# A change to a kernel

A Trainium2 kernel in raw Bass. Each change is traced through the code before it is run; then its result is given, and at the end why.

## The inputs

From the reference program:

~~~python
kernel_name = 'mk_xattn_seq_d2_seqx_r4_96f1b7'
~~~

The reference program's inputs, by name, type and shape:

~~~text
x: float32 [8, 256, 256]
ctx_1024: float32 [8, 256, 256]
L0_xattn_mmha_wq: float32 [256, 256]
L0_xattn_mmha_wq_b: float32 [256]
L0_xattn_mmha_wk: float32 [256, 256]
L0_xattn_mmha_wk_b: float32 [256]
L0_xattn_mmha_wv: float32 [256, 256]
L0_xattn_mmha_wv_b: float32 [256]
L0_xattn_mmha_wo: float32 [256, 256]
L0_xattn_mmha_wo_b: float32 [256]
L0_xattn_mha_wq: float32 [256, 256]
L0_xattn_mha_wq_b: float32 [256]
L0_xattn_mha_wk: float32 [256, 256]
L0_xattn_mha_wk_b: float32 [256]
L0_xattn_mha_wv: float32 [256, 256]
L0_xattn_mha_wv_b: float32 [256]
L0_xattn_mha_wo: float32 [256, 256]
L0_xattn_mha_wo_b: float32 [256]
L0_xattn_ln1_g: float32 [256]
L0_xattn_ln1_b: float32 [256]
L0_xattn_ln2_g: float32 [256]
L0_xattn_ln2_b: float32 [256]
L0_xattn_ln3_g: float32 [256]
L0_xattn_ln3_b: float32 [256]
L0_xattn_ffn_w1: float32 [256, 1024]
L0_xattn_ffn_b1: float32 [1024]
L0_xattn_ffn_w2: float32 [1024, 256]
L0_xattn_ffn_b2: float32 [256]
L1_xattn_sa_wq: float32 [256, 256]
L1_xattn_sa_bq: float32 [256]
L1_xattn_sa_wk: float32 [256, 256]
L1_xattn_sa_bk: float32 [256]
L1_xattn_sa_wv: float32 [256, 256]
L1_xattn_sa_bv: float32 [256]
L1_xattn_sa_wo: float32 [256, 256]
L1_xattn_sa_bo: float32 [256]
L1_xattn_ca_wq: float32 [256, 256]
L1_xattn_ca_bq: float32 [256]
L1_xattn_ca_wk: float32 [256, 256]
L1_xattn_ca_bk: float32 [256]
L1_xattn_ca_wv: float32 [256, 256]
L1_xattn_ca_bv: float32 [256]
L1_xattn_ca_wo: float32 [256, 256]
L1_xattn_ca_bo: float32 [256]
L1_xattn_ln1_g: float32 [256]
L1_xattn_ln1_b: float32 [256]
L1_xattn_ln2_g: float32 [256]
L1_xattn_ln2_b: float32 [256]
L1_xattn_ln3_g: float32 [256]
L1_xattn_ln3_b: float32 [256]
L1_xattn_router_w: float32 [256, 8]
L1_xattn_router_b: float32 [8]
L1_xattn_e_w1: float32 [8, 256, 1024]
L1_xattn_e_b1: float32 [8, 1024]
L1_xattn_e_w2: float32 [8, 1024, 256]
L1_xattn_e_b2: float32 [8, 256]
~~~

## The kernel

This version passes the check below. Parts that the changes do not touch are left out, as marked.

~~~python
from contextlib import ExitStack
import numpy as np
import concourse.bass as bass
from concourse import mybir
F32 = mybir.dt.float32
F32R = mybir.dt.float32r
BF16 = mybir.dt.bfloat16
U32 = mybir.dt.uint32
I32 = mybir.dt.int32
ALU = mybir.AluOpType
ACT = mybir.ActivationFunctionType
AX_X = mybir.AxisListType.X
P = 128
B, S, D = 8, 256, 256
H, DK = 16, 16
FF, E = 1024, 8
TILES = S // P
KC = D // P
FC = FF // P
HPC = H // KC
LANES = 4
TURNS = B // LANES
CALLS = 4
NCALL = CALLS * LANES
ALL_TILES = B * TILES
# ... lines 26 to 28 left out
GROUP = 256
GT = GROUP // P
TOP = 2
REGION = 2 * B * S
EXPERT_TILES = REGION // GROUP
SLOT_TILES = (TOP * B * S + E * (GROUP - 1)) // GROUP
assert SLOT_TILES % 2 == 1
PAIRS = SLOT_TILES // 2
PLACES = SLOT_TILES + 2
# ... lines 38 to 40 left out
LAG = {"scalar": {"ctx": 1, "T": 0.5, "q": 1, "k": 1, "v": 1, "out_T": 0.5, "up": 0.7, "head": 0.3, "shift": 0.5, "final_T": 0.5},
       "vector": {"max": 0.5, "q": 1.7, "k": 1.7, "wo": 1.2, "down": 2, "turn": 0.5, "out": 0.6, "ln": 1.3, "apply": 3, "router": 0.5},
       "gpsimd": {"T": 1, "ln": 1.4},
       "sync": {"ctx": 2, "q": 2, "k": 2, "shift": 1, "store": 1}}
MAX_PACE = 0.75
CAUSAL = (True, False, True, False)
def plan_slot(s):
    steps = []
    if 0 <= s - 3 < NCALL:
        c, lane = divmod(s - 3, LANES)
        steps += [(0.9, "weigh", lane, (c, 3)), (1.3, "out", lane, (c, 1)), (2.5, "turn", lane, c), (3.5, "out_T", lane, c), (5, "wo", lane, c)]
        if c == 1:
            steps += [(5.5, "ln", lane, FFN), (5.5, "apply", lane, FFN), (9.2, "T", lane, FFN)]
            steps += [(10.2 + j, "up", lane, j) for j in range(FC // 2)]
# ... lines 55 to 73 left out
    if 0 <= s - 1 < NCALL:
        c, lane = divmod(s - 1, LANES)
        steps += [(MAX_PACE * h, "max", lane, (c, h)) for h in range(H)]
        steps += [(MAX_PACE * H + 1.4, "shift", lane, c)]
# ... lines 78 to 93 left out
USES = {"ctx": 1, "T": 1, "q": 1, "k": 1, "v": 1, "shift": 1, "turn": 2, "out_T": 1, "wo": 1, "up": 1, "down": 1, "final_T": 1, "router": 1, "rank": 1}
# ... lines 95 to 102 left out
def build(nc, t, out):
    with ExitStack() as ctx:
        def sb(name, shape, dt=F32):
            return ctx.enter_context(nc.sbuf_tensor(name, shape, dt))
        x_rows = nc.dram_tensor("x_rows", [B, S, D], F32).ap()
        slots_x = nc.dram_tensor("slots_x", [X_TILES * GROUP, D], F32).ap()
# ... lines 109 to 117 left out
def attention_part(nc, t, x_rows, slots_x, zeros, ident, minus_half, eps, top, slot_of, next_slot):
    with ExitStack() as ctx:
        def sb(name, shape, dt=F32):
            return ctx.enter_context(nc.sbuf_tensor(name, shape, dt))
        def ring(n, name, shape, dt=F32):
# ... lines 123 to 125 left out
        def sem(name):
            return ctx.enter_context(nc.semaphore(name))
        wq = [sb(f"wq{c}", [P, KC, D]) for c in range(CALLS)]
        wk = [sb(f"wk{c}", [P, KC, D]) for c in range(CALLS)]
        wv = [sb(f"wv{c}", [P, KC, D]) for c in range(CALLS)]
        wo = [sb(f"wo{c}", [P, KC, D]) for c in range(CALLS)]
        w1 = sb("w1", [P, KC, FF])
        w2 = sb("w2", [P, FC, D])
        bq = sb("bq", [P, CALLS, KC])
        bk = sb("bk", [P, CALLS, KC])
        b1 = sb("b1", [P, FC])
        bv = sb("bv", [P, CALLS, KC])
        bo = sb("bo", [P, CALLS, D])
        b2 = sb("b2", [P, D])
# ... lines 140 to 143 left out
        gain = {k: sb(f"gain_{k}", [P, D]) for k in post}
        shift = {k: sb(f"shift_{k}", [P, D]) for k in post}
# ... lines 146 to 148 left out
        x = ring(LANES, "x", [P, TILES, D])
# ... lines 150 to 153 left out
        ctx_in = ring(2, "ctx_in", [P, TILES, D])
        h = ring(2, "h", [P, TILES, D])
# ... lines 156 to 161 left out
        before = sb("before", [P, P], BF16)
# ... lines 163 to 177 left out
        o = sb("o", [P, TILES, D])
        oT = sb("oT", [P, KC, S])
        hidden = sb("hidden", [P, FC, S])
# ... lines 181 to 184 left out
        centred = sb("centred", [P, TILES, D])
# ... lines 186 to 199 left out
        work_full = sem("work_full")
# ... lines 201 to 232 left out
        stored = sem("stored")
        def nth(it, kind, lane, arg):
# ... lines 235 to 263 left out
        def _(sp):
            def rows_of(src, it, lane):
                return src.rearrange("b (t p) d -> p (b t) d", p=P)[:, bass.ds((it * LANES + lane) * TILES, TILES), :]
# ... lines 267 to 278 left out
            for w, name in ((w1, "L0_xattn_ffn_w1"), (w2, "L0_xattn_ffn_w2")):
                sp.dma_start(w[:], t[name].rearrange("(k p) n -> p k n", p=P)).then_inc(loaded_ffn, 16)
            sp.wait_ge(consts, 1)
            sp.dma_start(slots_x[E * REGION:E * REGION + GROUP, :].rearrange("(g p) d -> p g d", p=P), zeros[:].unsqueeze(1).to_broadcast([P, GT, D])).then_inc(zeroed, 16)
            def stack_q(it, lane, c):
                buf = (c * LANES + lane) % 3
                sp.wait_ge(q_hi_ready, nth(it, "q", lane, c))
                for half in range(KC):
                    for row in (0, 2 * DK):
                        at = half * 64 + row
                        sp.dma_start(q_stack[buf][at:at + DK].bitcast(F32), q_hi[:, half, :].bitcast(F32)).then_inc(stacked[buf], 16)
                rows = q_stack[buf][3 * DK:3 * DK + 65:64].bitcast(F32)
                sp.dma_start(rows, zeros[0:2].unsqueeze(1).to_broadcast([2, HPC, S])).then_inc(stacked[buf], 16)
                sp.wait_ge(q_lo_ready, nth(it, "q", lane, c))
                for half in range(KC):
                    at = half * 64 + DK
                    sp.dma_start(q_stack[buf][at:at + DK].bitcast(F32), q_lo[:, half, :].bitcast(F32)).then_inc(stacked[buf], 16)
            def stack_k(it, lane, c):
                buf = (c * LANES + lane) % 3
                sp.wait_ge(k_hi_ready, nth(it, "k", lane, c))
                for half in range(KC):
                    for row in (0, DK):
                        at = half * 64 + row
                        sp.dma_start(k_stack[buf][at:at + DK].bitcast(F32), k_hi[:, half, :].bitcast(F32)).then_inc(stacked[buf], 16)
                sp.wait_ge(k_lo_ready, nth(it, "k", lane, c))
                for half in range(KC):
                    at = half * 64 + 2 * DK
                    sp.dma_start(k_stack[buf][at:at + DK].bitcast(F32), k_lo[:, half, :].bitcast(F32)).then_inc(stacked[buf], 16)
            def stack_shift(it, lane, c):
                sp.wait_ge(shift_T_ready, nth(it, "shift", lane, c))
                buf = (c * LANES + lane) % 3
                rows = q_stack[buf][3 * DK:3 * DK + 65:64].bitcast(F32)
                sp.dma_start(rows, neg_max_T[:].bitcast(F32)).then_inc(shift_stacked[buf], 16)
            def next_context(it, lane, _):
                sp.wait_ge(ctx_T_ready, nth(it, "ctx", lane, 0))
                if lane < 2:
                    load_context(it, lane + 2)
                else:
                    load_context((it + 1) % TURNS, lane - 2)
            def store(it, lane, _):
                sp.wait_ge(work_full, filled(it, "final_T", lane, FINAL))
                sp.dma_start(rows_of(x_rows, it, lane), x[lane][:]).then_inc(stored, 16)
            def load(it, lane, when):
                if when == "late":
                    sp.wait_ge(x_free[lane - 2], it + FREE_AT_FIRST)
                    load_x(it, lane)
                else:
                    sp.wait_ge(scattered[lane], SCATTER * (it + 1))
                    load_x((it + 1) % TURNS, lane)
# ... lines 328 to 333 stand in the diff
                sp.wait_ge(scattered[lane], SCATTER * TURNS)
            for i in range(2):
                sp.wait_ge(ctx_loaded[i], 16 * (2 * TURNS + 1))
        @block.gpsimd
        def _(pool):
            pool.memset(ident[:], 0.0)
            pool.memset(minus_half[:], -0.5)
            pool.memset(eps[:], EPS)
            pool.memset(mask_qk[:], 0.0)
            pool.memset(mask_kq[:], 0.0)
            pool.memset(ident_b[:], 0.0)
            pool.memset(zeros[:], 0.0)
            pool.memset(ones[:], 1.0)
            pool.iota(iota_e[:], pattern=[[1, E]], base=0, channel_multiplier=0, allow_small_or_imprecise_dtypes=True)
            pool.iota(next_slot[:], pattern=[[REGION, E]], base=0, channel_multiplier=0, allow_small_or_imprecise_dtypes=True)
            for buf in v:
                pool.memset(buf[:], 1.0)
            pool.memset(k_stack[2][:].bitcast(F32), 1.0)
            pool.memset(q_stack[2][:].bitcast(F32), 0.0)
            pool.drain()
            for m in (ident, ident_b):
                pool.affine_select(out=m[:], in_=m[:], compare_op=ALU.not_equal, fill=1.0, base=0, pattern=[[-1, P]], channel_multiplier=1)
            pool.affine_select(out=before[:], in_=ones[:], compare_op=ALU.is_gt, fill=0.0, base=0, pattern=[[1, P]], channel_multiplier=-1)
            pool.affine_select(out=mask_qk[:], in_=mask_qk[:], compare_op=ALU.is_ge, fill=MASKED, base=0, pattern=[[-1, P]], channel_multiplier=1)
            pool.affine_select(out=mask_kq[:], in_=mask_kq[:], compare_op=ALU.is_ge, fill=MASKED, base=0, pattern=[[1, P]], channel_multiplier=-1)
            pool.drain()
            pool.sem_inc(consts, 1)
            def inverse_root(it, lane, stage):
                pool.wait_ge(var_ready, nth(it, "ln", lane, stage))
                pool.tensor_tensor(var_eps[:], mean_var[:, :, 1], eps[:], ALU.add)
                pool.drain()
                pool.tensor_tensor(rstd[:], var_eps[:], minus_half[:], ALU.pow).then_inc(rstd_ready, 1)
            pool.wait_ge(loaded_rows, 16 * FIRST_ROWS)
            def add_bias(it, lane, stage):
                if stage == 1 and lane == 0:
                    pool.wait_ge(loaded_rest, 16 * REST_ROWS)
                pool.wait_ge(work_full, filled(it, "T", lane, stage))
                row = b2[:] if stage == FFN else bo[:, stage, :]
                pool.tensor_tensor(x[lane][:], x[lane][:], row.unsqueeze(1).to_broadcast([P, TILES, D]), ALU.add).then_inc(x_biased, 1)
            def scatter(it, lane, stage):
                pool.wait_ge(slots_ready, nth(it, "rank", lane, stage))
                pool.sem_inc(gate, 1)
                for i in range(TILES):
                    for j in range(TOP):
                        pool.indirect_dma_start(slots_x, bass.IndirectOffsetOnAxis(ap=slots[lane][:, j, i:i + 1], axis=0), x[lane][:, i, :], None).then_inc(scattered[lane], 16)
            def free_x(it, lane, _):
                pool.wait_ge(scattered[lane], SCATTER * (it + 1))
# ... lines 381 to 384 left out
        def _(pe):
# ... lines 386 to 400 left out
            def rows_T(it, lane, stage):
# ... lines 402 to 404 left out
                else:
                    pe.wait_ge(h_ready, nth(it, "ln", lane, stage))
# ... lines 407 to 414 left out
            def project_q(it, lane, c):
                pe.wait_ge(reordered, c + 1)
                pe.wait_ge(hT_ready, nth(it, "T", lane, c))
                project(it, "q", lane, c, wq, hT[lane % 2])
            def project_k(it, lane, c):
                if not CAUSAL[c]:
                    pe.wait_ge(ctx_T_ready, nth(it, "ctx", lane, 0))
                project(it, "k", lane, c, wk, hT[lane % 2] if CAUSAL[c] else cT[lane])
            def project_rows(it, kind, lane, arg, w, src, chunks):
                dst = take(it, kind, lane, arg)
                for i in range(TILES):
                    for k in range(chunks):
                        last = pe.matmul(dst[:, i * D:(i + 1) * D], src[:, k, i * P:(i + 1) * P], w[:, k, :], start=(k == 0), stop=(k == chunks - 1))
# ... lines 428 to 445 left out
            def shift_T(it, lane, c):
# ... lines 447 to 449 left out
                dst = take(it, "shift", lane, c)
# ... lines 451 to 468 left out
            def weigh_values(it, lane, arg):
# ... lines 470 to 472 left out
                if g == 0:
                    pe.wait_ge(v_ready, nth(it, "v", lane, c))
# ... lines 475 to 493 left out
            def out_T(it, lane, c):
                pe.wait_ge(o_ready, nth(it, "turn", lane, c))
                transpose_rows(take(it, "out_T", lane, c), o).then_inc(work_full, 1)
            def out_project(it, lane, c):
                pe.wait_ge(oT_ready, nth(it, "out_T", lane, c))
                project_rows(it, "wo", lane, c, wo[c], oT, KC)
            def final_T(it, lane, stage):
                pe.wait_ge(h_ready, nth(it, "ln", lane, stage))
                transpose_rows(take(it, "final_T", lane, stage), x[lane]).then_inc(work_full, 1)
            def router(it, lane, stage):
                pe.wait_ge(final_T_ready, nth(it, "final_T", lane, stage))
# ... lines 505 to 509 left out
            def rank(it, lane, stage):
                pe.wait_ge(both_ready, nth(it, "router", lane, stage))
# ... lines 512 to 514 left out
            def up(it, lane, j):
                if j == 0:
                    pe.wait_ge(loaded_ffn, 16 * 2)
                    pe.wait_ge(hT_ready, nth(it, "T", lane, FFN))
# ... lines 519 to 524 left out
            def down(it, lane, _):
                pe.wait_ge(hidden_ready, nth(it, "up", lane, FC // 2 - 1))
                project_rows(it, "down", lane, FFN, w2, hidden, FC)
            with pe.Fori(0, TURNS) as it:
                run(it, {"ctx": ctx_T, "T": rows_T, "q": project_q, "k": project_k, "v": project_v, "max": scores_for_max,
                             "shift": shift_T, "head": scores, "weigh": weigh_values, "turn": turn, "out_T": out_T, "wo": out_project, "up": up, "down": down,
                         "final_T": final_T, "router": router, "rank": rank}, {})
        @block.scalar
        def _(act):
            def load_biases(c, done):
# ... lines 535 to 540 left out
                act.dma_start(bo[:, c, :], t[biases[c].format("o")].partition_broadcast(P)).then_inc(done, 16)
# ... lines 542 to 551 left out
            for k, name in post.items():
                act.dma_start(gain[k][:], t[name + "_g"].partition_broadcast(P)).then_inc(loaded_rest, 16)
                act.dma_start(shift[k][:], t[name + "_b"].partition_broadcast(P)).then_inc(loaded_rest, 16)
            with nc.allow_non_contiguous_dma(reason="1024 biases"):
                act.dma_start(b1[:], t["L0_xattn_ffn_b1"].rearrange("(f p) -> p f", p=P)).then_inc(loaded_rest, 16)
            act.dma_start(b2[:], t["L0_xattn_ffn_b2"].partition_broadcast(P)).then_inc(loaded_rest, 16)
            act.dma_start(router_w[:], t["L1_xattn_router_w"].rearrange("(k p) n -> p k n", p=P)).then_inc(loaded_rest, 16)
            act.dma_start(router_b[:], t["L1_xattn_router_b"].partition_broadcast(P)).then_inc(loaded_rest, 16)
# ... lines 560 to 590 left out
            def shift_T(it, lane, c):
                act.wait_ge(work_full, filled(it, "shift", lane, c))
                act.activation(neg_max_T[:], bank("shift", lane, c)[0:H, 0:S], ACT.Copy).then_inc(shift_T_ready, 1)
                act.drain()
                act.sem_inc(freed("shift", lane, c), 1)
# ... lines 596 to 607 left out
            def up(it, lane, j):
                act.wait_ge(work_full, filled(it, "up", lane, j))
                for m in range(2):
                    f = 2 * j + m
                    act.activation(hidden[:, f, :], bank("up", lane, j)[:, m * S:(m + 1) * S], ACT.Relu, bias=b1[:, f:f + 1])
                act.drain()
                act.sem_inc(freed("up", lane, j), 1)
# ... lines 615 to 623 left out
            with act.Fori(0, TURNS) as it:
                run(it, {"ctx": ctx_T, "v": values, "T": rows_T, "q": hi_part("q", q_hi, bq, q_hi_ready), "k": hi_part("k", k_hi, bk, k_hi_ready),
                              "shift": shift_T, "head": exps, "out_T": out_T, "up": up, "final_T": final_T}, LAG["scalar"])
        @block.vector
        def _(dve):
# ... lines 629 to 654 left out
            def apply_norm(it, lane, stage):
                src = x[lane]
                if stage in post:
                    for i in range(TILES):
                        dve.scalar_tensor_tensor(out=centred[:, i, :], in0=src[:, i, :], scalar=mean_var[:, i, 0:1], in1=gain[stage][:], op0=ALU.subtract, op1=ALU.mult)
                    dve.drain()
                dve.wait_ge(rstd_ready, nth(it, "ln", lane, stage))
                for i in range(TILES):
                    if stage in post:
                        last = dve.scalar_tensor_tensor(out=src[:, i, :], in0=centred[:, i, :], scalar=rstd[:, i:i + 1], in1=shift[stage][:], op0=ALU.mult, op1=ALU.add)
                    else:
                        last = dve.tensor_scalar(h[lane % 2][:, i, :], src[:, i, :], mean_var[:, i, 0:1], rstd[:, i:i + 1], ALU.subtract, ALU.mult)
                last.then_inc(h_ready, 1)
                dve.drain()
            def lo_part(kind, hi, dst, bias, hi_ready, ready):
                def step(it, lane, c):
                    if c == 1 and lane == 0:
                        dve.wait_ge(loaded_rest, 16 * REST_ROWS)
                    dve.wait_ge(hi_ready, nth(it, kind, lane, c))
                    for half in range(KC):
                        dve.scalar_tensor_tensor(out=dst[:, half, :], in0=bank(kind, lane, c)[:, half * S:(half + 1) * S], scalar=bias[:, c, half:half + 1],
                                                 in1=hi[:, half, :].bitcast(F32), op0=ALU.add, op1=ALU.subtract)
# ... lines 677 to 706 left out
            def residual(it, kind, lane, arg, stage):
                dve.wait_ge(work_full, filled(it, kind, lane, arg))
                dve.wait_ge(x_biased, nth(it, "T", lane, stage))
# ... lines 710 to 712 left out
            def choose(it, lane, stage):
# ... lines 714 to 722 left out
                dve.tensor_copy(top[:, bass.ds((it * LANES + lane) * TILES, TILES), :], ordered[:])
# ... lines 724 to 731 left out
            def give_slots(it, lane, stage):
# ... lines 733 to 747 left out
                dve.tensor_copy(slot_of[:, :, bass.ds((it * LANES + lane) * TILES, TILES)], slot_f[:])
            with dve.Fori(0, TURNS) as it:
                run(it, {"ln": norm, "apply": apply_norm, "q": lo_part("q", q_hi, q_lo, bq, q_hi_ready, q_lo_ready), "k": lo_part("k", k_hi, k_lo, bk, k_hi_ready, k_lo_ready),
                              "max": row_max, "out": copy_out, "turn": normalise,
                              "wo": lambda it, lane, c: residual(it, "wo", lane, c, c),
                              "down": lambda it, lane, _: residual(it, "down", lane, FFN, FFN),
                          "router": choose, "rank": give_slots}, LAG["vector"])
def count_residuals():
    place, n = {}, 0
    for _, kind, lane, arg in STEPS:
        if kind in ("wo", "down"):
            place[kind, lane, arg] = n
            n += 1
    return place
X_PLACE = count_residuals()
def moe_part(nc, t, out, x_rows, slots_x, zeros, ident, minus_half, top, slot_of, next_slot):
    with ExitStack() as ctx:
        def sb(name, shape, dt=F32):
            return ctx.enter_context(nc.sbuf_tensor(name, shape, dt))
        def two(name, shape, dt=F32):
            return [sb(f"{name}{i}", shape, dt) for i in range(2)]
        def sem(name):
            return ctx.enter_context(nc.semaphore(name))
        x_all = sb("x_all", [P, ALL_TILES, D])
        b1 = sb("e_b1", [P, E, FC])
        gain = sb("ln3_gain", [P, D])
        shift = sb("ln3_shift", [P, D])
        iota_e = sb("iota_e", [P, E])
        iota_s = sb("iota_s", [P, PLACES])
        counts = sb("counts", [P, E])
        free_slot = sb("free_slot", [P, E], I32)
        tiles_i = sb("tiles_i", [P, E], I32)
        tiles_f = sb("tiles_f", [P, E])
        ends = [sb(f"ends{i}", [P, E]) for i in range(2)]
        past = sb("past", [P, PLACES, E])
        tiles_past = sb("tiles_past", [P, PLACES, E])
        passed = sb("passed", [P, PLACES])
        start = sb("start", [P, PLACES])
        source_f = sb("source_f", [P, PLACES])
        tile_expert = sb("tile_expert", [P, PLACES], I32)
        tile_source = sb("tile_source", [P, PLACES], I32)
        picks = TOP * ALL_TILES
        gap = sb("gap", [P, ALL_TILES, E])
        total = sb("total", [P, ALL_TILES])
        ratio = sb("ratio", [P, ALL_TILES])
        share = sb("share", [P, ALL_TILES, TOP])
        picked_f = sb("picked_f", [P, picks])
        expert_i = sb("expert_i", [P, picks], U32)
        expert_f = sb("expert_f", [P, picks])
        moved = sb("moved", [P, E])
# ... lines 798 to 804 stand in the diff
        b2_e = two("e_b2_", [P, D])
        rows = two("rows", [P, GT, D])
        rows_hi, rows_lo = two("rows_hi", [P, KC, GROUP], F32R), two("rows_lo", [P, KC, GROUP], F32R)
        hidden = sb("e_hidden", [P, FC, GROUP])
        hidden_hi, hidden_lo = two("e_hidden_hi", [P, FC, GROUP], F32R), two("e_hidden_lo", [P, FC, GROUP], F32R)
        result = two("result", [P, GT, D])
        GOT = 4
        got = [sb(f"got{i}", [P, TOP, TILES, D]) for i in range(GOT)]
        stats = sb("e_stats", [P, TILES, 6])
        mean_var = sb("e_mean_var", [P, TILES, 2])
        var_eps = sb("e_var_eps", [P, TILES])
        rstd = sb("e_rstd", [P, TILES])
        centred = sb("centred_e", [P, TILES, D])
        y = two("e_y", [P, TILES, D])
        bank = [ctx.enter_context(nc.psum_tensor(f"moe{i}", [P, 512], F32)) for i in range(8)]
        up_bank, down_bank, turn_bank = bank[0:4], bank[4:6], bank[6:8]
        slots_y = nc.dram_tensor("slots_y", [SLOT_TILES * GROUP, D], F32).ap()
# ... lines 822 to 828 stand in the diff
        tails_zeroed = sem("tails_zeroed")
        gaps, exps = sem("gaps"), sem("exps")
# ... lines 831 to 837 stand in the diff
        w1_lo_ready = sem("w1_lo_ready")
        w2_hi_ready = sem("w2_hi_ready")
        w2_lo_ready = sem("w2_lo_ready")
        rows_T_full = sem("rows_T_full")
        rows_hi_ready = sem("rows_hi_ready")
        rows_lo_ready = sem("rows_lo_ready")
        up_full = sem("up_full")
        hidden_ready = sem("e_hidden_ready")
        hidden_hi_ready = sem("hidden_hi_ready")
        hidden_lo_ready = sem("hidden_lo_ready")
        b1_ready = sem("e_b1_ready")
        down_full = sem("down_full")
        result_ready = sem("result_ready")
        written = [sem(f"written{i}") for i in range(2)]
        gathered = [sem(f"gathered{b}") for b in range(B)]
        summed = sem("summed")
# ... lines 854 to 867 stand in the diff
                return sp.value_load(tile_expert[0:1, bass.ds(s, 1)], min_val=0, max_val=E - 1)
            def source(s):
# ... lines 870 to 877 stand in the diff
                sp.dma_start(rows[i][:], x_tiles[:, bass.ds(at * GT, GT), :]).then_inc(rows_loaded[i], 16)
            def write(s, i):
                sp.wait_ge(result_ready, s + 1)
                sp.dma_start(y_tiles[:, bass.ds(s * GT, GT), :], result[i][:]).then_inc(written[i], 16)
# ... lines 882 to 905 stand in the diff
                for i in (1, 0):
# ... lines 907 to 920 stand in the diff
                sp.wait_ge(rows_loaded[i], 16 * (PAIRS + 2 - i))
            out_rows = out.rearrange("b (t p) d -> p (b t) d", p=P)
            for b in range(B):
                sp.wait_ge(y_ready, b + 1)
                sp.dma_start(out_rows[:, b * TILES:(b + 1) * TILES, :], y[b % 2][:]).then_inc(y_out[b % 2], 16)
            for i in range(2):
                sp.wait_ge(y_out[i], 16 * (B // 2))
        @block.gpsimd
        def _(pool):
            pool.iota(iota_e[:], pattern=[[1, E]], base=0, channel_multiplier=0, allow_small_or_imprecise_dtypes=True)
# ... lines 931 to 947 stand in the diff
            def inverse_root(b):
                pool.wait_ge(var_ready, b + 1)
                pool.tensor_tensor(rstd[:], var_eps[:], minus_half[:], ALU.pow).then_inc(rstd_ready, 1)
            for b in range(B):
                if b >= GOT:
                    pool.wait_ge(summed, b - GOT + 1)
                for m in range(TILES):
                    for j in range(TOP):
                        at = j * ALL_TILES + b * TILES + m
                        pool.indirect_dma_start(got[b % GOT][:, j, m, :], None, slots_y, bass.IndirectOffsetOnAxis(ap=result_slot[:, at:at + 1], axis=0)).then_inc(gathered[b], 16)
                if b >= 1:
                    inverse_root(b - 1)
            inverse_root(B - 1)
        @block.tensor
        def _(pe):
            def turn(n, i, nth):
                pe.wait_ge(rows_loaded[i], 16 * nth)
                for k in range(KC):
                    for m in range(GT):
                        last = pe.transpose(turn_bank[i][:, k * GROUP + m * P:k * GROUP + (m + 1) * P], rows[i][:, m, k * P:(k + 1) * P], ident[:])
                last.then_inc(rows_T_full, 1)
            def pair_products(dst, lhs, rhs, first, end):
                for m, (a, b) in enumerate(((0, 0), (1, 0), (0, 1))):
                    last = pe.matmul(dst, lhs[a], rhs[b], start=first and m == 0, stop=end and m == 2)
                return last
            def up(n, i):
                pe.wait_ge(rows_lo_ready, n + 1)
                for q in range(QUARTERS):
                    pe.wait_ge(w1_lo_ready, n * QUARTERS + q + 1)
                    if not isinstance(n, int):
                        pe.wait_ge(hidden_ready, (n - 1) * QUARTERS + q + 1)
                    for m in range(2):
                        f = 2 * q + m
                        for k in range(KC):
                            last = pair_products(up_bank[q][:, m * GROUP:(m + 1) * GROUP], [w[i][:, k, f * P:(f + 1) * P] for w in (w1_hi, w1_lo)],
                                                 [r[i][:, k, :] for r in (rows_hi, rows_lo)], k == 0, k == KC - 1)
                    last.then_inc(up_full, 1)
            def down(n, i):
                for m in range(GT):
                    for f in range(FC):
                        if m == 0 and f % 2 == 0:
                            pe.wait_ge(w2_lo_ready, n * QUARTERS + f // 2 + 1)
                            pe.wait_ge(hidden_lo_ready, n * QUARTERS + f // 2 + 1)
                        last = pair_products(down_bank[i][:, m * D:(m + 1) * D], [h[i][:, f, m * P:(m + 1) * P] for h in (hidden_hi, hidden_lo)],
                                             [w[i][:, f, :] for w in (w2_hi, w2_lo)], f == 0, f == FC - 1)
                last.then_inc(down_full, 1)
            turn(0, 0, 1)
            up(0, 0)
            turn(1, 1, 1)
            with pe.Fori(0, PAIRS) as j:
# ... lines 998 to 1004 left out
        def _(act):
            def first_high(i, nth, q):
                if q == 0:
                    act.wait_ge(w1_loaded[i], 16 * nth)
# ... lines 1009 to 1013 left out
            def step(n, i, nth):
                act.wait_ge(b1_ready, n + 1)
                for q in range(QUARTERS):
                    first_high(1 - i, nth, q)
                    if not isinstance(n, int):
                        act.wait_ge(hidden_lo_ready, (n - 1) * QUARTERS + q + 1)
                    act.wait_ge(up_full, n * QUARTERS + q + 1)
# ... lines 1021 to 1028 left out
            for e in range(E):
                at = act.value_load(free_slot[0:1, e:e + 1], min_val=0, max_val=E * REGION - GROUP)
                act.dma_start(slots_x[bass.ds(at, GROUP), :].rearrange("(g p) d -> p g d", p=P), zeros[:].unsqueeze(1).to_broadcast([P, GT, D])).then_inc(tails_zeroed, 16)
            act.wait_ge(gaps, 1)
            act.activation(gap[:].rearrange("p t e -> p (t e)"), gap[:].rearrange("p t e -> p (t e)"), ACT.Exp).then_inc(exps, 1)
            for q in range(QUARTERS):
                first_high(0, 1, q)
            act.wait_ge(gaps, 2)
            act.activation(ratio[:], ratio[:], ACT.Exp).then_inc(exps, 1)
            rows_high(0, 0)
            step(0, 0, 1)
            with act.Fori(0, PAIRS) as j:
                for i in (1, 0):
                    step(j * 2 + 2 - i, i, j + 2)
        @block.vector
        def _(dve):
            def then(_):
                dve.drain()
            wide = [P, ALL_TILES, E]
            then(dve.tensor_copy(free_slot[:], next_slot[:]))
            dve.sem_inc(counted, 1)
            dve.tensor_tensor(gap[:], top[:], top[:, :, 0:1].to_broadcast(wide), ALU.subtract).then_inc(gaps, 1)
            dve.wait_ge(made, 1)
            then(dve.scalar_tensor_tensor(out=counts[:], in0=iota_e[:], scalar=-float(REGION), in1=next_slot[:], op0=ALU.mult, op1=ALU.add))
            then(dve.tensor_scalar(tiles_i[:], counts[:], float(GROUP - 1), None, ALU.add))
            then(dve.tensor_scalar(tiles_i[:], tiles_i[:], GROUP.bit_length() - 1, None, ALU.logical_shift_right))
            dve.tensor_copy(tiles_f[:], tiles_i[:])
            then(dve.tensor_copy(ends[0][:], tiles_i[:]))
            at = 0
            for step in (1, 2, 4):
                dve.tensor_copy(ends[1 - at][:, 0:step], ends[at][:, 0:step])
                then(dve.tensor_tensor(ends[1 - at][:, step:], ends[at][:, step:], ends[at][:, :-step], ALU.add))
                at = 1 - at
            end = ends[at]
            then(dve.tensor_tensor(past[:], end[:].unsqueeze(1).to_broadcast([P, PLACES, E]), iota_s[:].unsqueeze(2).to_broadcast([P, PLACES, E]), ALU.is_le))
            dve.tensor_tensor(tiles_past[:], past[:], tiles_f[:].unsqueeze(1).to_broadcast([P, PLACES, E]), ALU.mult)
            then(dve.tensor_reduce(passed[:], past[:], AX_X, ALU.add))
            dve.tensor_reduce(start[:], tiles_past[:], AX_X, ALU.add)
            dve.tensor_scalar(tile_expert[:], passed[:], float(E - 1), None, ALU.min)
            then(dve.scalar_tensor_tensor(out=source_f[:], in0=passed[:], scalar=float(EXPERT_TILES), in1=iota_s[:], op0=ALU.mult, op1=ALU.add))
            then(dve.tensor_tensor(source_f[:], source_f[:], start[:], ALU.subtract))
            then(dve.tensor_scalar(tile_source[:], source_f[:], float(E * EXPERT_TILES), None, ALU.min))
            dve.sem_inc(tiles_known, 1)
            def fetch_bias(s, i):
                e = dve.value_load(tile_expert[0:1, bass.ds(s, 1)], min_val=0, max_val=E - 1)
                dve.tensor_copy(b1_e[i][:].unsqueeze(1), b1[:, bass.ds(e, 1), :]).then_inc(b1_ready, 1)
            def first_low(s, i, q):
                dve.wait_ge(w1_hi_ready, s * QUARTERS + q + 1)
                cols = slice(q * 2 * P, (q + 1) * 2 * P)
# ... lines 1078 to 1084 stand in the diff
            def hidden_low(n, i, q):
                dve.wait_ge(hidden_hi_ready, n * QUARTERS + q + 1)
                dve.tensor_tensor(hidden_lo[i][:, 2 * q:2 * q + 2, :], hidden[:, 2 * q:2 * q + 2, :], hidden_hi[i][:, 2 * q:2 * q + 2, :].bitcast(F32), ALU.subtract).then_inc(hidden_lo_ready, 1)
            def add_bias(n, i, nth):
                dve.wait_ge(b2_loaded[i], 16 * nth)
                dve.wait_ge(written[i], 16 * nth)
                dve.wait_ge(down_full, n + 1)
                dve.tensor_tensor(result[i][:], down_bank[i][:].rearrange("p (g d) -> p g d", g=GT), b2_e[i][:].unsqueeze(1).to_broadcast([P, GT, D]), ALU.add).then_inc(result_ready, 1)
            def shares():
                dve.wait_ge(exps, 1)
                then(dve.tensor_reduce(total[:], gap[:], AX_X, ALU.add))
                then(dve.reciprocal(total[:], total[:]))
                then(dve.tensor_tensor(gap[:, :, 0:TOP], gap[:, :, 0:TOP], total[:].unsqueeze(2).to_broadcast([P, ALL_TILES, TOP]), ALU.mult))
                dve.tensor_tensor(ratio[:], gap[:, :, 1], gap[:, :, 0], ALU.subtract).then_inc(gaps, 1)
                dve.wait_ge(exps, 2)
                then(dve.tensor_scalar(total[:], ratio[:], 1.0, None, ALU.add))
                then(dve.reciprocal(share[:, :, 0], total[:]))
                then(dve.tensor_tensor(share[:, :, 1], ratio[:], share[:, :, 0], ALU.mult))
            def result_places():
                dve.tensor_copy(picked_f[:], slot_of[:].rearrange("p j t -> p (j t)"))
                then(dve.tensor_scalar(expert_i[:], slot_of[:].rearrange("p j t -> p (j t)"), REGION.bit_length() - 1, None, ALU.logical_shift_right))
                dve.tensor_copy(expert_f[:], expert_i[:])
                then(dve.tensor_tensor(moved[:], end[:], tiles_f[:], ALU.subtract))
                then(dve.scalar_tensor_tensor(out=moved[:], in0=iota_e[:], scalar=-float(EXPERT_TILES), in1=moved[:], op0=ALU.mult, op1=ALU.add))
                shape = [P, picks, E]
                then(dve.tensor_tensor(is_expert[:], expert_f[:].unsqueeze(2).to_broadcast(shape), iota_e[:].unsqueeze(1).to_broadcast(shape), ALU.is_equal))
                then(dve.tensor_tensor(is_expert[:], is_expert[:], moved[:].unsqueeze(1).to_broadcast(shape), ALU.mult))
                then(dve.tensor_reduce(expert_f[:], is_expert[:], AX_X, ALU.add))
                then(dve.scalar_tensor_tensor(out=result_slot[:], in0=expert_f[:], scalar=float(GROUP), in1=picked_f[:], op0=ALU.mult, op1=ALU.add))
                dve.sem_inc(results_known, 1)
            def step(n, i):
                fetch_bias(n + 1, 1 - i)
                for q in range(QUARTERS):
                    first_low(n + 1, 1 - i, q)
                    hidden_low(n, i, q)
                rows_low(n + 1, 1 - i)
                for q in range(QUARTERS):
# ... lines 1122 to 1128 stand in the diff
            shares()
            rows_low(0, 0)
            step(0, 0)
            result_places()
            with dve.Fori(0, PAIRS) as j:
                for i in (1, 0):
                    n = j * 2 + 2 - i
# ... lines 1136 to 1142 stand in the diff
                dve.wait_ge(gathered[b], 16 * TOP * TILES)
                for j in range(TOP):
                    for m in rows_b:
                        last = dve.scalar_tensor_tensor(out=x_all[:, m, :], in0=got[b % GOT][:, j, m - b * TILES, :], scalar=share[:, m, j:j + 1], in1=x_all[:, m, :], op0=ALU.mult, op1=ALU.add)
                    if j == TOP - 1:
                        last.then_inc(summed, 1)
                    then(last)
                for m in rows_b:
                    last = dve.bn_stats(stats[:, m - b * TILES, :], x_all[:, m, :])
                then(last)
                for m in range(TILES):
                    last = dve.bn_aggr(mean_var[:, m, :], stats[:, m, :])
                then(last)
                dve.tensor_scalar(var_eps[:], mean_var[:, :, 1], EPS, None, ALU.add).then_inc(var_ready, 1)
                for m in rows_b:
                    last = dve.scalar_tensor_tensor(out=centred[:, m - b * TILES, :], in0=x_all[:, m, :], scalar=mean_var[:, m - b * TILES, 0:1], in1=gain[:], op0=ALU.subtract, op1=ALU.mult)
                then(last)
                dve.wait_ge(rstd_ready, b + 1)
                if b >= 2:
                    dve.wait_ge(y_out[b % 2], 16 * (b // 2))
                for m in range(TILES):
                    last = dve.scalar_tensor_tensor(out=y[b % 2][:, m, :], in0=centred[:, m, :], scalar=rstd[:, m:m + 1], in1=shift[:], op0=ALU.mult, op1=ALU.add)
                last.then_inc(y_ready, 1)
                then(last)
_OUT = ((B, S, D), "float32")
def kernel(**inputs):
    from concourse import bacc
    from concourse.bass_utils import run_bass_kernel_spmd
    nc = bacc.Bacc("TRN2", target_bir_lowering=False, num_devices=1)
    arrays, tensors = {}, {}
    for name, value in inputs.items():
        a = np.ascontiguousarray(value)
        arrays[f"in_{name}"] = a
        tensors[name] = nc.dram_tensor(f"in_{name}", a.shape, mybir.dt.from_np(a.dtype), kind="ExternalInput").ap()
    out = nc.dram_tensor("out_0", _OUT[0], F32, kind="ExternalOutput").ap()
    build(nc, tensors, out)
    r = run_bass_kernel_spmd(nc, [arrays], core_ids=[0])
    return r.results[0]["out_0"]
~~~

## The check

Each version is built for the chip and then run in the instruction-level simulator with its race detector on. The run must end, and the outputs must be finite and agree with the reference within bounds. A version can fail by a data race, a semaphore race, a deadlock, NaN or inf, wrong values, a read of memory that it has not written, or a refusal by the build. The simulator fills memory that was never written with NaN and refuses most reads of bytes that still belong to an earlier tile.

## Change 1, to the kernel above

~~~diff
--- before.py
+++ after.py
@@ -328,6 +328,7 @@
             with sp.Fori(0, TURNS) as it:
                 run(it, {"ctx": next_context, "q": stack_q, "k": stack_k, "shift": stack_shift, "store": store, "load": load}, LAG["sync"])
             sp.wait_ge(zeroed, 16)
+            sp.wait_ge(stored, 16 * B)
             for lane in (0, 1):
                 sp.wait_ge(x_in[lane], 16 * (TURNS + 1))
             for lane in range(LANES):
@@ -798,7 +799,7 @@
         is_expert = sb("is_expert", [P, picks, E])
         result_slot = sb("result_slot", [P, picks], U32)
         w1 = two("e_w1", [P, KC, FF])
-        w2 = sb("e_w2", [P, FC, D])
+        w2 = two("e_w2", [P, FC, D])
         w1_hi, w1_lo = two("e_w1_hi", [P, KC, FF], F32R), two("e_w1_lo", [P, KC, FF], F32R)
         w2_hi, w2_lo = two("e_w2_hi", [P, FC, D], F32R), two("e_w2_lo", [P, FC, D], F32R)
         b1_e = two("e_b1_", [P, FC])
@@ -822,7 +823,8 @@
         x_tiles = slots_x.rearrange("(s g p) d -> p (s g) d", p=P, g=GT)
         y_tiles = slots_y.rearrange("(s g p) d -> p (s g) d", p=P, g=GT)
         gate = sem("gate")
-        small = sem("small_loaded")
+        b1_loaded = sem("b1_loaded")
+        norm_loaded = sem("norm_loaded")
         x_loaded = sem("x_loaded")
         made = sem("made")
         counted = sem("counted")
@@ -831,7 +833,7 @@
         tiles_known = sem("tiles_known")
         results_known = sem("results_known")
         w1_loaded = [sem(f"w1_loaded{i}") for i in range(2)]
-        w2_loaded = sem("w2_loaded")
+        w2_loaded = [sem(f"w2_loaded{i}") for i in range(2)]
         b2_loaded = [sem(f"b2_loaded{i}") for i in range(2)]
         rows_loaded = [sem(f"rows_loaded{i}") for i in range(2)]
         w1_hi_ready = sem("w1_hi_ready")
@@ -854,14 +856,13 @@
         var_ready, rstd_ready = sem("e_var_ready"), sem("e_rstd_ready")
         y_ready = sem("y_ready")
         y_out = [sem(f"y_out{i}") for i in range(2)]
-        SMALL_LOADS = 3
         QUARTERS = FC // 2
         last_tile = SLOT_TILES - 1
         block = ctx.enter_context(nc.Block())
         @block.sync
         def _(sp):
             with nc.allow_non_contiguous_dma(reason="biases"):
-                sp.dma_start(b1[:], t["L1_xattn_e_b1"].rearrange("e (f p) -> p e f", p=P)).then_inc(small, 16)
+                sp.dma_start(b1[:], t["L1_xattn_e_b1"].rearrange("e (f p) -> p e f", p=P)).then_inc(b1_loaded, 16)
             w1_rows = t["L1_xattn_e_w1"].rearrange("e (k p) n -> p (e k) n", p=P)
             w2_rows = t["L1_xattn_e_w2"].rearrange("e (k p) n -> p (e k) n", p=P)
             def expert(s):
@@ -870,8 +871,8 @@
                 return sp.value_load(tile_source[0:1, bass.ds(s, 1)], min_val=0, max_val=E * EXPERT_TILES)
             def fetch_first(e, i):
                 sp.dma_start(w1[i][:], w1_rows[:, bass.ds(e * KC, KC), :]).then_inc(w1_loaded[i], 16)
-            def fetch_second(e):
-                sp.dma_start(w2[:], w2_rows[:, bass.ds(e * FC, FC), :]).then_inc(w2_loaded, 16)
+            def fetch_second(e, i):
+                sp.dma_start(w2[i][:], w2_rows[:, bass.ds(e * FC, FC), :]).then_inc(w2_loaded[i], 16)
             def fetch_bias(e, i):
                 sp.dma_start(b2_e[i][:].unsqueeze(1), t["L1_xattn_e_b2"][bass.ds(e, 1), :].partition_broadcast(P)).then_inc(b2_loaded[i], 16)
             def fetch_rows(at, i):
@@ -882,24 +883,25 @@
             sp.wait_ge(tiles_known, 1)
             e0, e1 = expert(0), expert(1)
             fetch_first(e0, 0)
-            fetch_second(e0)
+            fetch_second(e0, 0)
             fetch_bias(e0, 0)
             at0, at1 = source(0), source(1)
             sp.wait_ge(tails_zeroed, 16 * E)
             fetch_rows(at0, 0)
             fetch_rows(at1, 1)
             fetch_first(e1, 1)
-            sp.wait_ge(w2_lo_ready, QUARTERS)
-            fetch_second(e1)
+            fetch_second(e1, 1)
             fetch_bias(e1, 1)
             sp.dma_start(x_all[:], x_rows.rearrange("b (t p) d -> p (b t) d", p=P)).then_inc(x_loaded, 16)
-            sp.dma_start(gain[:], t["L1_xattn_ln3_g"].partition_broadcast(P)).then_inc(small, 16)
-            sp.dma_start(shift[:], t["L1_xattn_ln3_b"].partition_broadcast(P)).then_inc(small, 16)
+            sp.dma_start(gain[:], t["L1_xattn_ln3_g"].partition_broadcast(P)).then_inc(norm_loaded, 16)
+            sp.dma_start(shift[:], t["L1_xattn_ln3_b"].partition_broadcast(P)).then_inc(norm_loaded, 16)
             def step(n, i, e, at):
                 sp.wait_ge(rows_T_full, n + 1)
                 fetch_rows(at, i)
                 sp.wait_ge(w1_lo_ready, (n + 1) * QUARTERS)
                 fetch_first(e, i)
+                sp.wait_ge(w2_lo_ready, (n + 1) * QUARTERS)
+                fetch_second(e, i)
             e2, at2 = expert(2), source(2)
             step(0, 0, e2, at2)
             with sp.Fori(0, PAIRS) as j:
@@ -907,14 +909,13 @@
                     n = j * 2 + 2 - i
                     e, next_e, at = expert(n + 2), expert(n + 1), source(n + 2)
                     step(n, i, e, at)
-                    sp.wait_ge(w2_lo_ready, (n + 1) * QUARTERS)
-                    fetch_second(next_e)
                     write(n - 1, 1 - i)
                     fetch_bias(next_e, 1 - i)
             write(last_tile, 0)
             for i in range(2):
                 sp.wait_ge(w1_loaded[i], 16 * (PAIRS + 2 - i))
-            sp.wait_ge(w2_loaded, 16 * (SLOT_TILES + 1))
+            for i in range(2):
+                sp.wait_ge(w2_loaded[i], 16 * (PAIRS + 2 - i))
             sp.wait_ge(b2_loaded[0], 16 * (PAIRS + 1))
             sp.wait_ge(b2_loaded[1], 16 * (PAIRS + 1))
             for i in range(2):
@@ -931,17 +932,17 @@
             pool.iota(iota_s[:], pattern=[[1, PLACES]], base=0, channel_multiplier=0, allow_small_or_imprecise_dtypes=True)
             pool.drain()
             pool.sem_inc(made, 1)
-            def second_high(s, i):
-                pool.wait_ge(w2_loaded, 16 * (s + 1))
+            def second_high(i, nth):
+                pool.wait_ge(w2_loaded[i], 16 * nth)
                 pool.sem_inc(gate, 1)
                 for q in range(QUARTERS):
-                    pool.tensor_copy(w2_hi[i][:, 2 * q:2 * q + 2, :], w2[:, 2 * q:2 * q + 2, :]).then_inc(w2_hi_ready, 1)
-            second_high(0, 0)
+                    pool.tensor_copy(w2_hi[i][:, 2 * q:2 * q + 2, :], w2[i][:, 2 * q:2 * q + 2, :]).then_inc(w2_hi_ready, 1)
+            second_high(0, 1)
             with pool.Fori(0, PAIRS) as j:
                 for i in (1, 0):
                     n = j * 2 + 2 - i
                     pool.wait_ge(up_full, n * QUARTERS + 1)
-                    second_high(n, i)
+                    second_high(i, j + 2 - i)
             for i in range(2):
                 pool.wait_ge(written[i], 16 * (PAIRS + 1 - i) + WRITTEN_AT_FIRST)
             pool.wait_ge(results_known, 1)
@@ -1078,7 +1079,7 @@
                 dve.tensor_tensor(w1_lo[i][:, :, cols], w1[i][:, :, cols], w1_hi[i][:, :, cols].bitcast(F32), ALU.subtract).then_inc(w1_lo_ready, 1)
             def second_low(s, i, q):
                 dve.wait_ge(w2_hi_ready, s * QUARTERS + q + 1)
-                dve.tensor_tensor(w2_lo[i][:, 2 * q:2 * q + 2, :], w2[:, 2 * q:2 * q + 2, :], w2_hi[i][:, 2 * q:2 * q + 2, :].bitcast(F32), ALU.subtract).then_inc(w2_lo_ready, 1)
+                dve.tensor_tensor(w2_lo[i][:, 2 * q:2 * q + 2, :], w2[i][:, 2 * q:2 * q + 2, :], w2_hi[i][:, 2 * q:2 * q + 2, :].bitcast(F32), ALU.subtract).then_inc(w2_lo_ready, 1)
             def rows_low(n, i):
                 dve.wait_ge(rows_hi_ready, n + 1)
                 dve.tensor_tensor(rows_lo[i][:].rearrange("p k g -> p (k g)"), turn_bank[i][:], rows_hi[i][:].bitcast(F32).rearrange("p k g -> p (k g)"), ALU.subtract).then_inc(rows_lo_ready, 1)
@@ -1122,7 +1123,7 @@
                     second_low(n, i, q)
             for i in range(2):
                 dve.sem_inc(written[i], WRITTEN_AT_FIRST)
-            dve.wait_ge(small, 16)
+            dve.wait_ge(b1_loaded, 16)
             fetch_bias(0, 0)
             for q in range(QUARTERS):
                 first_low(0, 0, q)
@@ -1136,7 +1137,7 @@
                     step(n, i)
                     add_bias(n - 1, 1 - i, j + 1)
             add_bias(last_tile, 0, PAIRS + 1)
-            dve.wait_ge(small, 16 * SMALL_LOADS)
+            dve.wait_ge(norm_loaded, 16 * 2)
             dve.wait_ge(x_loaded, 16)
             for b in range(B):
                 rows_b = range(b * TILES, (b + 1) * TILES)
~~~

### Trace

1. The hunks in order.
 - Sync engine, end of attention: adds `sp.wait_ge(stored, 16 * B)`.
 - `w2` becomes two buffers `[P, FC, D]`.
 - `small` splits into `b1_loaded` and `norm_loaded`; `SMALL_LOADS` goes.
 - `w2_loaded` becomes a list of two.
 - `b1` load increments `b1_loaded`.
 - `fetch_second` takes `i`, writes `w2[i]`, increments `w2_loaded[i]`.
 - Prologue: drops `wait_ge(w2_lo_ready, QUARTERS)`, fetches `e1` into buffer 1; `gain` and `shift` increment `norm_loaded`.
 - `step` gains the `w2_lo_ready` wait and `fetch_second(e, i)`; the loop loses its own pair, which used `next_e`.
 - Final waits per buffer.
 - gpsimd `second_high(i, nth)`; vector `second_low` reads `w2[i]`; two vector waits renamed.

2. Constants. SLOT_TILES = (4096 + 2040) // 256 = 23, PAIRS = 11, PLACES = 25, FC = 8, QUARTERS = 4, TURNS = 2, REGION = 4096. The tiles n run 0 to 22.

3. Can `stored` reach 128? `store` issues one DMA with `then_inc(stored, 16)` per lane and turn, so 4 lanes × 2 turns = 8 DMAs, 128 in all, if the plan has one store per lane and turn. That plan is in left-out lines, but every lane must reach `x_rows` for `x_all`. The wait is for the full total and sits after the loop on the issuing engine, so partial counts of several DMAs cannot satisfy it. It also orders the stores before the later read of `x_rows`, which now may be issued earlier.

4. Does the second `w2` fit? Bytes per partition: `x_all` 16384; `b1`, `gain`, `shift` 2304; the small iota, count, `past` and tile tables about 2424; `gap` to `share` 768; picks tables with `is_expert` 1568. Subtotal 23448. `w1` 16384, `w2` 16384, the eight hi/lo weight halves 65536: 121752. `b1_e` 64, `b2_e` 2048, `rows` 4096, `rows_hi/lo` 8192, `hidden` 8192, `hidden_hi/lo` 32768, `result` 4096, `got` 16384, stats 80, `centred` 2048, `y` 4096: 203816. The outer tensors (`zeros`, `ident`, `top`, `slot_of` and the rest) add about 2.2 KiB by their uses, giving near 206040. The Trainium skill's SBUF page gives about 208 KiB usable, 212992 bytes. Some 6.8 KiB remain, enough for ordinary rounding of the small tensors.

5. Could `b1_loaded` and `norm_loaded` be met by the wrong increment? `b1_loaded` has one DMA of 16 and one wait at 16 before `fetch_bias(0, 0)`. `norm_loaded` has two DMAs and one wait at 32. With the old shared `small`, dropping the prologue wait could have let gain's increments meet the wait at 16; the split removes that. Other users of `small` in the printed code: none.

6. First trips of `w2`. Sync fetches s=0 into `w2[0]` and s=1 into `w2[1]` with no wait; nobody has used either. gpsimd `second_high(0, 1)` waits `w2_loaded[0]` ≥ 16 and makes `w2_hi_ready` 4. Vector `second_low(0, 0, q)` waits 1..4 of it and raises `w2_lo_ready` to 4. Sync `step(0, 0)` waits `w2_lo_ready` ≥ 4 before refetching `w2[0]` for s=2. Has gpsimd finished reading by then? Each `second_low` waits on that quarter's copy completion, so yes.

7. Loop counts. At j=0, i=1, n=1: gpsimd nth = 0+2-1 = 1, waits `w2_loaded[1]` ≥ 16, the prologue fetch. At i=0, n=2: nth = 2, waits `w2_loaded[0]` ≥ 32, the fetch of `step(0)`. Middle j=5: n=11, nth=6, since buffer 1's sixth fetch is s=11; n=12, nth=7, buffer 0's seventh is s=12. Last j=10: n=21, nth 11; n=22, nth 12. All agree.

8. Can two DMAs in flight share `w2_loaded[i]`? The fetch for s+2 waits `w2_lo_ready` ≥ 4(s+1), which needs the vector's reads of s, which need gpsimd to have passed its wait for s. So fetch s landed before s+2 is issued; no wait sees mixed increments. The two buffers, which can be in flight together in the prologue, have separate semaphores.

9. Does the freer order lose protection of `w2_hi[i]`? Formerly the load for n implied that all of `second_low(n-1)` was done. Now it implies only `second_low(n-2)`, but that is the reader of the same `w2_hi[i]`; n-1 uses the other. The matmul readers, `down(n-2)`, are kept off by `pool.wait_ge(up_full, n * QUARTERS + 1)`, provided `up(n)` follows `down(n-2)` on the tensor engine. The loop body there is left out and unchanged, and the old `w2_loaded` wait never covered `down(n-2)` either. `w2_lo[i]` is protected through the same `w2_hi_ready` chain.

10. Deadlock? In the prologue the sync engine waits `w2_lo_ready` ≥ 4 after issuing w1 for tiles 0, 1 and 2, rows 0, 1, 2 and both w2. Vector `step(0, 0)` needs w1 of tile 1, hidden of tile 0 and rows 1, all issued. At n=1 sync waits `w2_lo_ready` ≥ 8; vector `step(1, 1)` needs w1 and rows of tile 2 and w2 of tile 1, all issued. It precedes `add_bias(0, 0)`, and `write(0, 0)` comes after that wait, as in the old order. At general n, sync's `step(n)` waits on vector `step(n)`, which needs fetches up to `step(n-1)`. The bias of n-1 was fetched in earlier trips. No cycle opens.

11. The tail. `step` at n=22 reads `expert(24)`, the last of 25 places, clamped to E-1, so the weight read is in bounds. Buffer 0 gets s=0,2,..,24: 13 fetches; buffer 1 gets s=1,..,23: 12. The waits 16*(PAIRS+2-i) are 208 and 192, exact. `w2_lo_ready` ends at 23*4 = 92, the last wait's value.

12. `next_e` is still used by `fetch_bias`, and w2 fetches now use `e` = expert(n+2), correct for slot n+2. New operands keep the earlier shapes and dtypes; all are SBUF tensors, and gpsimd touches no PSUM.

13. Weighing. The riskiest access is the refetch of `w2[i]` while gpsimd or vector may still read it; `sp.wait_ge(w2_lo_ready, (n + 1) * QUARTERS)` closes it. Space is the second concern, with several KiB spare. The forecast is that the version passes.

Verdict before the run: it passes the check (chance of passing: 90 in 100).

### Result

The version passed the check.

## Why change 1 passed

A near version failed with a data race:

~~~text
RaceCondition: Single-core race (core 0)
READ(x_rows) without proper synchronization with prior op WRITE(x_rows) that updates stored to 128, but this READ only waited on stored >= 112. Both are SDMA packets (numbered per (queue, engine) ring, over the whole run, in the order their producers registered them): prior is packets on HWDGE queue of SP (qSPDynamicHW) engines 0,1,2,3,4,5,6,7,8,9,10,11,12,13,14,15 (#494 on engine 0); current is packets on HWDGE queue of SP (qSPDynamicHW) engines 0,1,2,3,4,5,6,7,8,9,10,11,12,13,14,15 (#504 on engine 0): same ring (engine 0), but no packet from #494 up to (not including) #504 carries DMB, and a [cut]
[cut]
~~~

From that version to this one (the hunks that bear on the fault; one other is left out):

~~~diff
--- before.py
+++ after.py
@@ -329,4 +329,5 @@
                 run(it, {"ctx": next_context, "q": stack_q, "k": stack_k, "shift": stack_shift, "store": store, "load": load}, LAG["sync"])
             sp.wait_ge(zeroed, 16)
+            sp.wait_ge(stored, 16 * B)
             for lane in (0, 1):
                 sp.wait_ge(x_in[lane], 16 * (TURNS + 1))
@@ -823,5 +824,6 @@
         y_tiles = slots_y.rearrange("(s g p) d -> p (s g) d", p=P, g=GT)
         gate = sem("gate")
-        small = sem("small_loaded")
+        b1_loaded = sem("b1_loaded")
+        norm_loaded = sem("norm_loaded")
         x_loaded = sem("x_loaded")
         made = sem("made")
@@ -862,5 +863,5 @@
         def _(sp):
             with nc.allow_non_contiguous_dma(reason="biases"):
-                sp.dma_start(b1[:], t["L1_xattn_e_b1"].rearrange("e (f p) -> p e f", p=P)).then_inc(small, 16)
+                sp.dma_start(b1[:], t["L1_xattn_e_b1"].rearrange("e (f p) -> p e f", p=P)).then_inc(b1_loaded, 16)
             w1_rows = t["L1_xattn_e_w1"].rearrange("e (k p) n -> p (e k) n", p=P)
             w2_rows = t["L1_xattn_e_w2"].rearrange("e (k p) n -> p (e k) n", p=P)
@@ -893,6 +894,6 @@
             fetch_bias(e1, 1)
             sp.dma_start(x_all[:], x_rows.rearrange("b (t p) d -> p (b t) d", p=P)).then_inc(x_loaded, 16)
-            sp.dma_start(gain[:], t["L1_xattn_ln3_g"].partition_broadcast(P)).then_inc(small, 16)
-            sp.dma_start(shift[:], t["L1_xattn_ln3_b"].partition_broadcast(P)).then_inc(small, 16)
+            sp.dma_start(gain[:], t["L1_xattn_ln3_g"].partition_broadcast(P)).then_inc(norm_loaded, 16)
+            sp.dma_start(shift[:], t["L1_xattn_ln3_b"].partition_broadcast(P)).then_inc(norm_loaded, 16)
             def step(n, i, e, at):
                 sp.wait_ge(rows_T_full, n + 1)
@@ -1123,5 +1124,5 @@
             for i in range(2):
                 dve.sem_inc(written[i], WRITTEN_AT_FIRST)
-            dve.wait_ge(small, 16)
+            dve.wait_ge(b1_loaded, 16)
             fetch_bias(0, 0)
             for q in range(QUARTERS):
@@ -1137,5 +1138,5 @@
                     add_bias(n - 1, 1 - i, j + 1)
             add_bias(last_tile, 0, PAIRS + 1)
-            dve.wait_ge(small, 16 * SMALL_LOADS)
+            dve.wait_ge(norm_loaded, 16 * 2)
             dve.wait_ge(x_loaded, 16)
             for b in range(B):
~~~

The place that could most easily break is the load of `x_all` from `x_rows`. Attention writes `x_rows` by eight stores, each `.then_inc(stored, 16)`. The old prologue held the sync engine at `sp.wait_ge(w2_lo_ready, QUARTERS)` before that load; change 1 removes it, so the load can be issued earlier. Both DMAs go out on the SP queue, and the Trainium skill's DMA page states that the same queue or engine does not order one DMA's read after another's write: the completion semaphore must be waited on.

`sp.wait_ge(stored, 16 * B)` waits for 128, the full total of eight stores, before the sync engine leaves attention. The near version lacked it. Its message names exactly this pair: the write that takes `stored` to 128, and a read that "only waited on stored >= 112". Seven stores were covered; the last was not.

The kernel before the change also lacked the line and passed. What covered the last store there is likely the removed wait.

The near version also shared `small` among `b1`, `gain` and `shift`. With the wait gone, the latter two could increment beside `dve.wait_ge(small, 16)`. The split into `b1_loaded` and `norm_loaded` removes that; the printed part of the message does not name it.

On a chip. No chip run of this version is shown, and a pass in the simulator leaves that open.

The trace in hindsight. The forecast was right. Step 3 decided it: a full-total wait of 128 orders every store before the read of `x_rows`. Step 5 rightly closed the second risk, the shared `small`. Step 8's chain is sound: the refetch waits on `w2_lo_ready`, which implies the earlier load landed. Recounting gives 23 tiles, 11 pairs, 13 and 12 fetches, 208 and 192: all hold. Step 3 rested on the left-out plan for one store per lane and turn; the message's 128 supports it. Step 4 estimated the outer tensors; the build settles that the space suffices. Step 9 rested on the left-out tensor loop; the pass leaves that order settled for the checker only.

To carry over. When a change removes a wait ahead of a DMA that reads DRAM written by earlier DMAs, check that the full total of the writers' completion semaphore is still waited on, or that another wait still covers the last write, before that read is issued, even on the same queue.
